# A change to a kernel

A Trainium2 kernel in raw Bass. Each change is traced through the code before it is run; then its result is given, and at the end why.

## The inputs

From the reference program:

~~~python
kernel_name = 'mk_vit_tower_d1_tok_img1024_r4_8afc2c'
~~~

The reference program's inputs, by name, type and shape:

~~~text
x: float32 [64, 3, 96, 96]
L0_tok_ln1_w: float32 [768]
L0_tok_ln1_b: float32 [768]
L0_tok_lin_w: float32 [768, 256]
L0_tok_lin_b: float32 [256]
L0_tok_ln2_w: float32 [256]
L0_tok_ln2_b: float32 [256]
L0_tok_pos_embedding: float32 [1, 37, 256]
L0_tok_cls_token: float32 [1, 1, 256]
L0_attn_Wq: float32 [256, 256]
L0_attn_bq: float32 [256]
L0_attn_Wk: float32 [256, 256]
L0_attn_bk: float32 [256]
L0_attn_Wv: float32 [256, 256]
L0_attn_bv: float32 [256]
L0_attn_Wo: float32 [256, 256]
L0_attn_bo: float32 [256]
L0_ffn_Wg: float32 [256, 1024]
L0_ffn_bg: float32 [1024]
L0_ffn_Wu: float32 [256, 1024]
L0_ffn_bu: float32 [1024]
L0_ffn_Wd: float32 [1024, 256]
L0_ffn_bd: float32 [256]
L0_ffn_Wq: float32 [256, 512]
L0_ffn_keys: float32 [4, 64, 2, 64]
L0_ffn_down_embed: float32 [1024, 256]
L0_ffn_up_embed: float32 [1024, 256]
~~~

## The kernel

This version passes the check below. Parts that the changes do not touch are left out, as marked.

~~~python
from contextlib import ExitStack
import concourse.bass as bass
from concourse import mybir
F32 = mybir.dt.float32
BF16 = mybir.dt.bfloat16
ALU = mybir.AluOpType
ACT = mybir.ActivationFunctionType
AX = mybir.AxisListType.X
B, CH, IMG, P = 64, 3, 96, 16
NP_ = (IMG // P) ** 2
S = NP_ + 1
PD = P * P * CH
D = 256
H, DK = 16, 16
G = 3
R = G * S
C = R + 1
NA = -(-B // G)
KP = PD // 128
KD = D // 128
HC = H // KD
HB = H // 4
N = B * S
NB = -(-N // 128)
F = 1024
KF = F // 128
PH, NK, RET = 4, 64, 64
NE = 1024
XR = NE // NK
T8 = 8
EPS = 1e-5
BIG = 65536.0
def late(t, n):
    return not isinstance(t, int) or t >= n
def steps(engine, body, n, ahead, behind):
    first = -ahead
    lo = 4
    hi = n - ahead
    hi -= (hi - lo) % 2
    for t in range(first, lo):
        body(t // 2, t % 2, lambda k, t=t: 0 <= t + k < n)
    with engine.Fori(lo // 2, hi // 2) as j:
        for u in (0, 1):
            body(j, u, lambda k: True)
    for t in range(hi, n + behind):
        body(t // 2, t % 2, lambda k, t=t: 0 <= t + k < n)
def tile_at(j, u, k):
    q = u + k
    return 2 * j + q, j + q // 2, q % 2
def vit_tower(nc, I, out, h1_dram):
    with ExitStack() as ctx:
        def sb(name, shape, dt=F32):
            return ctx.enter_context(nc.sbuf_tensor(name, shape, dt))
        def sem(name):
            return ctx.enter_context(nc.semaphore(name))
        ident = sb("ident", [128, 128])
        nident = sb("nident", [C, C])
        headmask = sb("headmask", [128, HC])
        lin_w = sb("lin_w", [128, KP, D])
        ln1_w = sb("ln1_w", [128, KP])
        ln1_b = sb("ln1_b", [128, KP])
        ln1_b_rep = sb("ln1_b_rep", [128, KP, C])
        lin_bias = sb("lin_bias", [C, D])
        ln2_w = sb("ln2_w", [C, D])
# ... lines 65 to 67 left out
        wk = sb("wk", [128, KD, D])
        wv = sb("wv", [128, KD, D])
        wo = sb("wo", [128, KD, D])
        bq = sb("bq", [128, KD])
# ... lines 72 to 104 left out
        h1_stored = [sem("h1_stored0"), sem("h1_stored1")]
        with ExitStack() as ca:
            def sa(name, shape, dt=F32):
                return ca.enter_context(nc.sbuf_tensor(name, shape, dt))
            def pa(name, shape):
                return ca.enter_context(nc.psum_tensor(name, shape, F32))
# ... lines 111 to 119 left out
            rstd = sa("rstd", [C, 3, 2])
            xT = sa("xT", [128, KP, C])
            y = sa("y", [C, D])
            yn = sa("yn", [C, D])
# ... lines 124 to 126 left out
            hn = sa("hn", [C, D])
            hnT = sa("hnT", [128, KD, C])
            qT = sa("qT", [128, KD, C])
            kT = sa("kT", [128, KD, C])
# ... lines 131 to 144 left out
            ps_y = pa("ps_y", [128, 512])
            ps_l = pa("ps_l", [128, 512])
            ps_o = pa("ps_o", [128, 512])
            ps_s = pa("ps_s", [128, 4, 512])
            x_loaded = [ctx.enter_context(nc.semaphore(f"x_loaded{u}")) for u in (0, 1)]
# ... lines 150 to 155 left out
            ve_ready = [ctx.enter_context(nc.semaphore(f"ve_ready{k}")) for k in range(3)]
# ... lines 157 to 162 left out
            lin_ps = sem("lin_ps")
            y_ready = sem("y_ready")
            yn_ready = sem("yn_ready")
            yw_ready = sem("yw_ready")
# ... lines 167 to 178 left out
            qexp_ready = sem("qexp_ready")
            v_ready = sem("v_ready")
            s_ps = sem("s_ps")
            max_ready = sem("max_ready")
# ... lines 183 to 190 left out
            wo_ps = sem("wo_ps")
            h1_ready = sem("h1_ready")
            block = ca.enter_context(nc.Block())
            loads_a = [
# ... lines 195 to 198 left out
                (lin_bias[:, :], I["lin_b"].to_broadcast([C, D])),
                (wq[:, :, :], I["wq"]), (wk[:, :, :], I["wk"]), (wv[:, :, :], I["wv"]),
                (wo[:, :, :], I["wo"]), (bq[:, :], I["bq"]), (bk[:, :], I["bk"]),
                (bv[:, :], I["bv"].to_broadcast([C, D])), (bo[:, :], I["bo"].to_broadcast([C, D])),
# ... lines 203 to 219 left out
            def _(sp):
                def load_x(t, j, u):
                    if late(t, 2):
                        sp.wait_ge(xn_ready, t - 1)
                    sp.dma_start(xin[:, u, :], I["x"][t, :, :]).then_inc(x_loaded[u], 16)
                def store(t, j, u):
                    sp.wait_ge(h1_ready, t + 1)
                    if isinstance(t, int) and t == NA - 1:
                        new = B - (NA - 1) * G
                        sp.dma_start(h1_dram[(B - new) * S:B * S, :],
                                     h1[R - new * S:R, u, :]).then_inc(h1_stored[u], 16)
                    else:
                        sp.dma_start(h1_dram[bass.ds(t * R, R), :], h1[0:R, u, :]).then_inc(h1_stored[u], 16)
                def body(j, u, has):
                    if has(4):
                        load_x(*tile_at(j, u, 4))
                    if has(-1):
                        store(*tile_at(j, u, -1))
# ... lines 238 to 248 left out
                sp.dma_start(sum_lhs[C:C + 4, :], mask_b[:, C:2 * C]).then_inc(mask_moved, 16)
                steps(sp, body, NA, 4, 1)
                for u in (0, 1):
                    sp.wait_ge(h1_stored[u], 16 * ((NA + 1 - u) // 2))
            @block.gpsimd
            def _(pool):
                pool.memset(ln2_w[:, :], 0.0).then_inc(pos_zero, 1)
                pool.memset(pos_add[:, :], 0.0).then_inc(pos_zero, 1)
                pool.memset(pos[:, :], 0.0).then_inc(pos_zero, 1)
                pool.memset(sum_lhs[:, :], 1.0).then_inc(const_c, 1)
                pool.memset(eps[:, :], EPS).then_inc(const_f, 1)
                pool.memset(mhalf[:, :], -0.5).then_inc(const_f, 1)
                pool.wait_ge(const_f, 2)
                pool.wait_ge(w_a, n_loads_a)
                def make_rstd(k, t, var, dst):
                    pool.tensor_tensor(ve[:, k, :], var, eps[0:C, :], ALU.add).then_inc(ve_ready[k], 1)
                    pool.wait_ge(ve_ready[k], t + 1)
                    return pool.tensor_tensor(dst, ve[:, k, :], mhalf[0:C, :], ALU.pow)
                def body(j, u, has):
                    if has(1):
                        t, _, u1 = tile_at(j, u, 1)
                        pool.wait_ge(mv2_ready, t + 1)
                        make_rstd(1, t, mv2[:, u1, 1:2], rstd[:, 1, u1:u1 + 1]).then_inc(rstd2_ready, 1)
                    if has(0):
                        t = tile_at(j, u, 0)[0]
                        for half in (0, 1):
                            heads = slice(half * H // 2, (half + 1) * H // 2)
                            pool.wait_ge(max_ready, 4 * t + 2 * half + 2)
                            pool.tensor_tensor(diag[0:C, heads, :],
                                               nident[:, :].unsqueeze(1).to_broadcast([C, H // 2, C]),
                                               mx[:, heads].unsqueeze(2).to_broadcast([C, H // 2, C]),
                                               ALU.mult).then_inc(diag_ready, 1)
                    if has(3):
                        t, _, u3 = tile_at(j, u, 3)
                        pool.wait_ge(mv1_ready, t + 1)
                        make_rstd(0, t, mv1[:, u3, 1:2], rstd[:, 0, u3:u3 + 1]).then_inc(rstd1_ready, 1)
                    if has(1):
                        t, _, u1 = tile_at(j, u, 1)
                        pool.wait_ge(mv3_ready, t + 1)
                        make_rstd(2, t, mv3[:, u1, 1:2], rstd[:, 2, u1:u1 + 1]).then_inc(rstd3_ready, 1)
                    if has(1):
                        t, _, u1 = tile_at(j, u, 1)
                        pool.wait_ge(h_ready, t + 1)
                        if late(t, 2):
                            pool.wait_ge(h1_ready, t - 1)
                        pool.tensor_tensor(hb[:, u1, :], h[:, u1, :], bo[:, :], ALU.add).then_inc(hb_ready, 1)
                steps(pool, body, NA, 3, 1)
            @block.vector
            def _(dve):
                dve.wait_ge(w_a, n_loads_a)
                dve.tensor_copy(mask_b[:, :], mask_f[:, :]).then_inc(mask_ready, 1)
                dve.tensor_copy(ln1_b_rep[:, :, :],
                                ln1_b[:, :].unsqueeze(2).to_broadcast([128, KP, C])).then_inc(rep_ready, 1)
                dve.memset(v_aug[:, :, :, :], 1.0).then_inc(rep_ready, 1)
                dve.wait_ge(bias_ps, 1)
                dve.tensor_tensor(lin_bias[:, :], ps_l[0:C, 0:D], lin_bias[:, :], ALU.add).then_inc(rep_ready, 1)
                dve.tensor_tensor(lin_w[:, :, :], lin_w[:, :, :],
                                  ln1_w[:, :].unsqueeze(2).to_broadcast([128, KP, D]),
                                  ALU.mult).then_inc(fold_ready, 1)
                dve.wait_ge(w_b, n_loads_rows)
                dve.tensor_tensor(pos_add[:, :], pos_add[:, :], pos[:, :], ALU.add).then_inc(pos_ready, 1)
                dve.wait_ge(pos_ready, 1)
                dve.tensor_copy(headmask_b[:, :, :],
                                headmask[:, :].unsqueeze(2).to_broadcast([128, HC, C])).then_inc(rep_ready, 1)
                dve.wait_ge(rep_ready, 4)
                def aggregate(ready, mv, st, done, t, u):
                    if isinstance(t, int):
                        dve.wait_ge(ready, t + 1)
                    dve.bn_aggr(mv[:, u, :], st[:, u, :]).then_inc(done, 1)
                def normaliser(t, j, u):
                    if not isinstance(t, int):
                        dve.wait_ge(st2_ready, t + 3)
                    dve.wait_ge(pv_ps, t + 1)
                    pv = ps_o[0:C, 0:H * (DK + 1)].rearrange("p (h d) -> p h d", h=H)
                    dve.reciprocal(rden[:, :], pv[:, :, DK]).then_inc(rden_ready, 1)
                def normalise(t, j, u):
                    dve.wait_ge(rden_ready, t + 1)
                    pv = ps_o[0:C, 0:H * (DK + 1)].rearrange("p (h d) -> p h d", h=H)
                    dve.tensor_tensor(o[:, :].rearrange("p (h d) -> p h d", h=H), pv[:, :, 0:DK],
                                      rden[:, :].unsqueeze(2).to_broadcast([C, H, DK]),
                                      ALU.mult).then_inc(o_ready, 1)
                def row_max(t, j, u):
                    for b in range(4):
                        dve.wait_ge(s_ps, 4 * t + b + 1)
                        dve.tensor_reduce(mx[:, b * HB:(b + 1) * HB],
                                          ps_s[0:C, b, 0:HB * C].rearrange("p (h k) -> p h k", h=HB),
                                          AX, ALU.max).then_inc(max_ready, 1)
                def residual(t, j, u):
                    dve.wait_ge(wo_ps, t + 1)
                    dve.wait_ge(hb_ready, t + 1)
                    if late(t, 2):
                        dve.wait_ge(h1_stored[u], 16 * j)
                    if not isinstance(t, int):
                        dve.wait_ge(st3_ready, t + 3)
                    dve.tensor_tensor(h1[:, u, :], ps_o[0:C, 0:D], hb[:, u, :], ALU.add).then_inc(h1_ready, 1)
                def stats1(t, j, u):
                    dve.wait_ge(x_loaded[u], 16 * (j + 1))
                    dve.bn_stats(st1[:, u, 0:6], xin[:, u, 0:PD // 2])
                    dve.bn_stats(st1[:, u, 6:12], xin[:, u, PD // 2:PD]).then_inc(st1_ready, 1)
                def norm1(t, j, u):
                    dve.wait_ge(rstd1_ready, t + 1)
                    if late(t, 2):
                        dve.wait_ge(xT_ps, t - 1)
                    dve.tensor_scalar(xn[:, u, :], xin[:, u, :], mv1[:, u, 0:1], rstd[:, 0, u:u + 1],
                                      ALU.subtract, ALU.mult).then_inc(xn_ready, 1)
                def embed(t, j, u):
                    dve.wait_ge(lin_ps, t + 1)
                    dve.tensor_tensor(y[:, :], ps_l[0:C, 0:D], lin_bias[:, :], ALU.add).then_inc(y_ready, 1)
                    dve.wait_ge(y_ready, t + 1)
                    dve.bn_stats(st2[:, u, :], y[:, :]).then_inc(st2_ready, 1)
                def layer_norm2(t, j, u):
                    dve.wait_ge(rstd2_ready, t + 1)
                    dve.tensor_scalar(yn[:, :], y[:, :], mv2[:, u, 0:1], rstd[:, 1, u:u + 1],
                                      ALU.subtract, ALU.mult).then_inc(yn_ready, 1)
                def weigh(t, j, u):
                    if not isinstance(t, int):
                        dve.wait_ge(st1_ready, t + 3)
                    dve.wait_ge(yn_ready, t + 1)
                    dve.tensor_tensor(yw[:, :], yn[:, :], ln2_w[:, :], ALU.mult).then_inc(yw_ready, 1)
                def tokens(t, j, u):
                    dve.wait_ge(yw_ready, t + 1)
                    dve.tensor_tensor(h[:, u, :], yw[:, :], pos_add[:, :], ALU.add).then_inc(h_ready, 1)
                    dve.wait_ge(h_ready, t + 1)
                    dve.bn_stats(st3[:, u, :], h[:, u, :]).then_inc(st3_ready, 1)
                def norm3(t, j, u):
                    dve.wait_ge(rstd3_ready, t + 1)
                    dve.tensor_scalar(hn[:, :], h[:, u, :], mv3[:, u, 0:1], rstd[:, 2, u:u + 1],
                                      ALU.subtract, ALU.mult).then_inc(hn_ready, 1)
                def copy_hnT(t, j, u):
                    dve.wait_ge(hnT_ps, t + 1)
                    dve.tensor_copy(hnT[:, :, :],
                                    ps_y[:, 0:KD * C].rearrange("p (k c) -> p k c", k=KD)).then_inc(hnT_ready, 1)
                def expand(t, j, u):
                    dve.wait_ge(v_ps, t + 1)
                    dve.tensor_tensor(v_aug[:, u, :, 0:DK],
                                      ps_l[0:C, 0:D].rearrange("p (h d) -> p h d", h=H),
                                      bv[:, :].rearrange("p (h d) -> p h d", h=H), ALU.add).then_inc(v_ready, 1)
                    dve.wait_ge(kb_ready, t + 1)
                    for c in range(KD):
                        i = dve.tensor_tensor(k_exp[:, c, :, :], kTb[:, c, :].unsqueeze(1).to_broadcast([128, HC, C]),
                                              headmask_b[:, :, :], ALU.mult)
                    i.then_inc(kexp_ready, 1)
                    dve.wait_ge(qk_ready, t + 1)
                    for c in range(KD):
                        i = dve.tensor_tensor(q_exp[:, c, :, :], qT[:, c, :].unsqueeze(1).to_broadcast([128, HC, C]),
                                              headmask[:, :].unsqueeze(2).to_broadcast([128, HC, C]), ALU.mult)
                    i.then_inc(qexp_ready, 1)
                def body(j, u, has):
                    t1, u1 = tile_at(j, u, 1)[::2]
                    t3, u3 = tile_at(j, u, 3)[::2]
                    if has(1):
                        embed(*tile_at(j, u, 1))
                    if has(-1):
                        normaliser(*tile_at(j, u, -1))
                    if has(1):
                        aggregate(st2_ready, mv2, st2, mv2_ready, t1, u1)
                    if has(-1):
                        normalise(*tile_at(j, u, -1))
                    if has(0):
                        row_max(*tile_at(j, u, 0))
                    if has(1):
                        layer_norm2(*tile_at(j, u, 1))
                    if has(3):
                        stats1(*tile_at(j, u, 3))
                    if has(1):
                        weigh(*tile_at(j, u, 1))
                    if has(3):
                        aggregate(st1_ready, mv1, st1, mv1_ready, t3, u3)
                    if has(1):
                        tokens(*tile_at(j, u, 1))
                    if has(-1):
                        residual(*tile_at(j, u, -1))
                    if has(1):
                        aggregate(st3_ready, mv3, st3, mv3_ready, t1, u1)
                    if has(3):
                        norm1(*tile_at(j, u, 3))
                    if has(1):
                        norm3(*tile_at(j, u, 1))
                        copy_hnT(*tile_at(j, u, 1))
                        expand(*tile_at(j, u, 1))
                steps(dve, body, NA, 3, 1)
            @block.scalar
            def _(act):
                def copy_xT(t, j, u):
                    act.wait_ge(xT_ps, t + 1)
                    if late(t, 1):
                        act.wait_ge(lin_ps, t)
                    act.activation(xT[:, 0:4, :], ps_x[:, 0:4 * C].rearrange("p (k c) -> p k c", k=4), ACT.Copy)
                    act.activation(xT[:, 4:KP, :], ps_y[:, 0:2 * C].rearrange("p (k c) -> p k c", k=2),
                                   ACT.Copy).then_inc(xT_ready, 1)
                def copy_oT(t, j, u):
                    act.wait_ge(oT_ps, t + 1)
                    act.activation(oT[:, :, :], ps_o[:, 0:KD * C].rearrange("p (k c) -> p k c", k=KD),
                                   ACT.Copy).then_inc(oT_ready, 1)
                def exp_scores(t, j, u):
                    for b in range(4):
                        act.wait_ge(st_ps, 4 * t + b + 1)
                        i = act.activation(pT[:, b * HB:(b + 1) * HB, :],
                                           ps_s[0:C, b, 0:HB * C].rearrange("p (h q) -> p h q", h=HB),
                                           ACT.Exp, scale=float(DK) ** -0.5)
                    i.then_inc(p_ready, 1)
                def copy_qk(t, j, u):
                    act.wait_ge(k_ps, t + 1)
                    if late(t, 1):
                        act.wait_ge(qexp_ready, t)
                    for c in range(KD):
                        i = act.activation(kTb[:, c, :], ps_x[:, c * C:(c + 1) * C], ACT.Identity,
                                           bias=bk[:, c:c + 1])
                    i.then_inc(kb_ready, 1)
                    for c in range(KD):
                        act.activation(kT[:, c, :], ps_x[:, c * C:(c + 1) * C], ACT.Identity,
                                       bias=bk[:, c:c + 1])
                    act.wait_ge(q_ps, t + 1)
                    for c in range(KD):
                        i = act.activation(qT[:, c, :], ps_y[:, c * C:(c + 1) * C], ACT.Identity,
                                           bias=bq[:, c:c + 1])
                    i.then_inc(qk_ready, 1)
                    act.wait_ge(qk_ready, t + 1)
                    act.activation(qTb[:, :, :], qT[:, :, :], ACT.Copy).then_inc(qb_ready, 1)
                def body(j, u, has):
                    if has(-1):
                        copy_oT(*tile_at(j, u, -1))
                    if has(2):
                        copy_xT(*tile_at(j, u, 2))
                    if has(0):
                        exp_scores(*tile_at(j, u, 0))
                    if has(1):
                        copy_qk(*tile_at(j, u, 1))
                for dst, src in loads_b:
                    act.dma_start(dst, src).then_inc(w_b2, 16)
                act.wait_ge(w_a, n_loads_a)
                steps(act, body, NA, 3, 1)
                act.wait_ge(w_b2, 16 * len(loads_b))
            @block.tensor
            def _(pe):
                pe.wait_ge(w_a, n_loads_a)
                pe.wait_ge(rep_ready, 1)
                for k in range(KP):
                    i = pe.matmul(ps_l[0:C, 0:D], ln1_b_rep[:, k, :], lin_w[:, k, :], start=k == 0, stop=k == KP - 1)
                i.then_inc(bias_ps, 1)
                pe.wait_ge(mask_moved, 16 * (H // HB + 1))
                def transpose_x(t, j, u):
                    pe.wait_ge(xn_ready, t + 1)
                    if late(t, 2):
                        pe.wait_ge(qk_ready, t - 1)
                    for k in range(KP):
                        dst = ps_x[:, k * C:(k + 1) * C] if k < 4 else ps_y[:, (k - 4) * C:(k - 3) * C]
                        i = pe.transpose(dst, xn[:, u, k * 128:(k + 1) * 128], ident[0:C, 0:C])
                    i.then_inc(xT_ps, 1)
                def transpose_o(t, j, u):
                    pe.wait_ge(o_ready, t + 1)
                    for k in range(KD):
                        i = pe.transpose(ps_o[:, k * C:(k + 1) * C], o[:, k * 128:(k + 1) * 128], ident[0:C, 0:C])
                    i.then_inc(oT_ps, 1)
                def scores_for_max(t, j, u):
                    pe.wait_ge(kexp_ready, t + 1)
                    pe.wait_ge(qb_ready, t + 1)
                    if late(t, 1):
                        pe.wait_ge(p_ready, t)
                    for b in range(4):
                        c, s0 = b // 2, (b % 2) * HB
                        pe.matmul(ps_s[0:C, b, 0:HB * C], qTb[:, c, :], k_exp[:, c, s0:s0 + HB, :],
                                  start=True, stop=False)
                        pe.matmul(ps_s[0:C, b, 0:HB * C], mask_b[:, 0:C], mask_b[:, 2 * C:2 * C + HB * C],
                                  start=False, stop=True).then_inc(s_ps, 1)
                def project_o(t, j, u):
                    pe.wait_ge(oT_ready, t + 1)
                    for k in range(KD):
                        i = pe.matmul(ps_o[0:C, 0:D], oT[:, k, :], wo[:, k, :], start=k == 0, stop=k == KD - 1)
                    i.then_inc(wo_ps, 1)
                def scores(t, j, u):
                    pe.wait_ge(qexp_ready, t + 1)
                    for b in range(4):
                        c, s0 = b // 2, (b % 2) * HB
                        pe.wait_ge(max_ready, 4 * t + b + 1)
                        pe.matmul(ps_s[0:C, b, 0:HB * C], kT[:, c, :], q_exp[:, c, s0:s0 + HB, :],
                                  start=True, stop=False)
                def transpose_hn(t, j, u, has_next):
                    if has_next:
                        pe.wait_ge(xT_ready, t + 2)
                    pe.wait_ge(hn_ready, t + 1)
                    for k in range(KD):
                        i = pe.transpose(ps_y[:, k * C:(k + 1) * C], hn[:, k * 128:(k + 1) * 128], ident[0:C, 0:C])
                    i.then_inc(hnT_ps, 1)
                def shift(t, j, u):
                    for b in range(4):
                        if b % 2 == 0:
                            pe.wait_ge(diag_ready, 2 * t + b // 2 + 1)
                        pe.matmul(ps_s[0:C, b, 0:HB * C], sum_lhs[:, :], diag[:, b * HB:(b + 1) * HB, :],
                                  start=False, stop=True).then_inc(st_ps, 1)
                def project_qkv(t, j, u):
                    pe.wait_ge(hnT_ready, t + 1)
                    for k in range(KD):
                        i = pe.matmul(ps_l[0:C, 0:D], hnT[:, k, :], wv[:, k, :], start=k == 0, stop=k == KD - 1)
                    i.then_inc(v_ps, 1)
                    for w, ps, done in ((wk, ps_x, k_ps), (wq, ps_y, q_ps)):
                        for m in range(KD):
                            for k in range(KD):
                                i = pe.matmul(ps[:, m * C:(m + 1) * C],
                                              w[:, k, m * 128:(m + 1) * 128], hnT[:, k, :],
                                              start=k == 0, stop=k == KD - 1)
                        i.then_inc(done, 1)
                def linear(t, k):
                    if k == 0:
                        pe.wait_ge(xT_ready, t + 1)
                        if late(t, 1):
                            pe.wait_ge(v_ready, t)
                        else:
                            pe.wait_ge(fold_ready, 1)
                    i = pe.matmul(ps_l[0:C, 0:D], xT[:, k, :], lin_w[:, k, :], start=k == 0, stop=k == KP - 1)
                    if k == KP - 1:
                        i.then_inc(lin_ps, 1)
                def weighted_values(t, u, n):
                    if n == 0:
                        pe.wait_ge(p_ready, t + 1)
                        pe.wait_ge(v_ready, t + 1)
                        if late(t, 1):
                            pe.wait_ge(h1_ready, t)
                    i = pe.matmul(ps_o[0:C, n * (DK + 1):(n + 1) * (DK + 1)], pT[:, n, :],
                                  v_aug[:, u, n, :], start=True, stop=True)
                    if n == H - 1:
                        i.then_inc(pv_ps, 1)
                def body(j, u, has):
                    if has(0):
                        scores_for_max(*tile_at(j, u, 0))
                    if has(-1):
                        transpose_o(*tile_at(j, u, -1))
                    if has(2):
                        transpose_x(*tile_at(j, u, 2))
                    if has(-1):
                        project_o(*tile_at(j, u, -1))
                    if has(0):
                        scores(*tile_at(j, u, 0))
                        shift(*tile_at(j, u, 0))
                    if has(1):
                        transpose_hn(*tile_at(j, u, 1), has(2))
                    t0, t2 = tile_at(j, u, 0)[0], tile_at(j, u, 2)[0]
                    if has(1):
                        project_qkv(*tile_at(j, u, 1))
                    for k in range(KP):
                        if has(2):
                            linear(t2, k)
                        if has(0):
                            for n in range(k * H // KP, (k + 1) * H // KP):
                                weighted_values(t0, u, n)
                steps(pe, body, NA, 3, 1)
        with ExitStack() as cb:
            def sbb(name, shape, dt=F32):
                return cb.enter_context(nc.sbuf_tensor(name, shape, dt))
            def pb(name, shape):
                return cb.enter_context(nc.psum_tensor(name, shape, F32))
            hx = sbb("hx", [128, 4, D])
            hxb = sbb("hxb", [128, 2, D])
            stf = sbb("stf", [128, 2, 6])
            mvf = sbb("mvf", [128, 2, 2])
            vef = sbb("vef", [128, 1])
            rstdf = sbb("rstdf", [128, 2])
            hf = sbb("hf", [128, D])
            hfT = sbb("hfT", [128, KD, 128])
            sims = sbb("sims", [128, 2, 2, PH, NK])
            gate = sbb("gate", [128, 2, KF, 128])
            gate_t = sbb("gate_t", [128, 2, KF, 128])
            upp = sbb("upp", [128, 2, KF, 128])
            act_a = sbb("act_a", [128, KF, 128])
            hid = sbb("hid", [128, KF, 128])
            de_t = sbb("de_t", [128, NE])
            silu2 = sbb("silu2", [128, NE])
            top = sbb("top", [128, 2, PH, T8])
            grid = sbb("grid", [128, PH, T8, T8])
            best = sbb("best", [128, PH, T8])
            rel = sbb("rel", [128, PH, T8])
            erel = sbb("erel", [128, PH, T8])
            neg_m = sbb("neg_m", [128, PH])
            zsum = sbb("zsum", [128, PH])
            rz = sbb("rz", [128, PH])
            pair = sbb("pair", [128, PH, XR, NK])
            epair = sbb("epair", [128, PH, XR, NK])
            picked = sbb("picked", [128, PH])
            rest = sbb("rest", [128, PH])
            restw = sbb("restw", [128, PH])
            rest1 = sbb("rest1", [128, 1])
            coef = sbb("coef", [128, 2, NE])
            wgt = sbb("wgt", [128, NE])
            wT = sbb("wT", [128, NE // 128, 128])
            res = sbb("res", [128, 2, D])
            ps_m = pb("ps_m", [128, 512])
            ps_out = pb("ps_out", [128, 512])
            ps_e = pb("ps_e", [128, 2, 512])
            ps_g = pb("ps_g", [128, 2, 512])
            ps_u = pb("ps_u", [128, 2, 512])
            names = ("w_loaded w2_ready simw_ps simw_ready h_loaded0 h_loaded1 h_loaded2 h_loaded3 "
                     "stf_ready mvf_ready vef_ready rstdf_ready hf_ready hxb_ready hfT_ps hfT_ready "
                     "sim_ps sims_ready e_ps e_tanh gate_ps up_ps gate_ready gate_t_ready up_ready "
                     "silu_ready top_ready grid_ready best_ready rel_ready negm_ready erel_ready z_ready "
                     "rz_ready pair_ready epair_ready picked_ready act_ready hid_ready coef_step "
                     "rest_ready restw_ready rest1_ready coef_ready wgt_ready wT_ps wT_ready out_ps "
                     "res_ready stored0 stored1").split()
            q = {n: cb.enter_context(nc.semaphore("b_" + n)) for n in names}
            stored = [q["stored0"], q["stored1"]]
            h_loaded = [q[f"h_loaded{i}"] for i in range(4)]
            block = cb.enter_context(nc.Block())
            def rows_at(t):
                return N - 128 if isinstance(t, int) and t == NB - 1 else t * 128
            @block.sync
            def _(sp):
                def load_h(t, j, u):
                    if late(t, 2):
                        sp.wait_ge(q["hf_ready"], t - 1)
                        sp.wait_ge(q["hxb_ready"], t - 1)
                    sp.dma_start(hx[:, u, :], h1_dram[bass.ds(rows_at(t), 128), :]).then_inc(h_loaded[u], 16)
                def store(t, j, u):
                    sp.wait_ge(q["res_ready"], t + 1)
                    new = N - (NB - 1) * 128 if isinstance(t, int) and t == NB - 1 else 128
                    sp.dma_start(out[bass.ds(rows_at(t) + 128 - new, new), :],
                                 res[128 - new:128, u, :]).then_inc(stored[u], 16)
                def body(j, u, has):
                    if has(2):
                        load_h(*tile_at(j, u, 2))
                    if has(-1):
                        store(*tile_at(j, u, -1))
                steps(sp, body, NB, 2, 1)
                for u in (0, 1):
                    sp.wait_ge(stored[u], 16 * ((NB + 1 - u) // 2))
            @block.gpsimd
            def _(pool):
                def body(j, u, has):
                    if has(1):
                        t, tj, tu = tile_at(j, u, 1)
                        pool.wait_ge(q["mvf_ready"], t + 1)
                        pool.tensor_tensor(vef[:, :], mvf[:, tu, 1:2], eps[:, :], ALU.add).then_inc(q["vef_ready"], 1)
                        pool.wait_ge(q["vef_ready"], t + 1)
                        pool.tensor_tensor(rstdf[:, tu:tu + 1], vef[:, :], mhalf[:, :],
                                           ALU.pow).then_inc(q["rstdf_ready"], 1)
                        if late(t, 2):
                            pool.wait_ge(q["res_ready"], t - 1)
                        pool.tensor_tensor(hxb[:, tu, :], hx[:, tu, :], bd[:, :], ALU.add).then_inc(q["hxb_ready"], 1)
                steps(pool, body, NB, 2, 1)
            @block.vector
            def _(dve):
                dve.tensor_scalar(bg_half[:, :], bg[:, :], 0.5, None, ALU.mult).then_inc(q["w2_ready"], 1)
                dve.wait_ge(q["simw_ps"], 1)
                dve.tensor_copy(simw[:, :, :], ps_g[:, :, :]).then_inc(q["simw_ready"], 1)
                def stats(t, j, u):
                    dve.wait_ge(h_loaded[u], 16 * (j + 1))
                    dve.bn_stats(stf[:, u, :], hx[:, u, :]).then_inc(q["stf_ready"], 1)
                def aggregate(t, j, u):
                    if isinstance(t, int):
                        dve.wait_ge(q["stf_ready"], t + 1)
                    dve.bn_aggr(mvf[:, u, :], stf[:, u, :]).then_inc(q["mvf_ready"], 1)
                def norm(t, j, u):
                    dve.wait_ge(q["rstdf_ready"], t + 1)
                    if late(t, 1):
                        dve.wait_ge(q["hfT_ps"], t)
                    dve.tensor_scalar(hf[:, :], hx[:, u, :], mvf[:, u, 0:1], rstdf[:, u:u + 1],
                                      ALU.subtract, ALU.mult).then_inc(q["hf_ready"], 1)
                def expert_silu(t, j, u):
                    if not isinstance(t, int):
                        dve.wait_ge(q["stf_ready"], t + 2)
                    dve.wait_ge(q["sims_ready"], t + 1)
                    if late(t, 1):
                        dve.wait_ge(q["wgt_ready"], t)
                    dve.wait_ge(q["e_tanh"], t + 1)
                    dve.scalar_tensor_tensor(silu2[:, :], de_t[:, :], 1.0, ps_e[:, :, :].rearrange("p a b -> p (a b)"),
                                             ALU.add, ALU.mult).then_inc(q["silu_ready"], 1)
                def top_keys(t, j, u):
                    for p in range(2):
                        for n in range(PH):
                            i = dve.max(top[:, p, n, :], sims[:, u, p, n, :])
                    i.then_inc(q["top_ready"], 1)
                def top_pairs(t, j, u):
                    dve.wait_ge(q["top_ready"], t + 1)
                    dve.tensor_tensor(grid[:, :, :, :],
                                      top[:, 0, :, :].unsqueeze(3).to_broadcast([128, PH, T8, T8]),
                                      top[:, 1, :, :].unsqueeze(2).to_broadcast([128, PH, T8, T8]),
                                      ALU.add).then_inc(q["grid_ready"], 1)
                def best_pairs(t, j, u):
                    for n in range(PH):
                        i = dve.max(best[:, n, :], grid[:, n, :, :].rearrange("p a b -> p (a b)"))
                    i.then_inc(q["best_ready"], 1)
                def relative(t, j, u):
                    dve.wait_ge(q["best_ready"], t + 1)
                    dve.tensor_scalar(neg_m[:, :], best[:, :, 0], -1.0, None, ALU.mult).then_inc(q["negm_ready"], 1)
                    dve.tensor_tensor(rel[:, :, :], best[:, :, :],
                                      best[:, :, 0:1].to_broadcast([128, PH, T8]),
                                      ALU.subtract).then_inc(q["rel_ready"], 1)
                def normaliser(t, j, u):
                    dve.wait_ge(q["erel_ready"], t + 1)
                    dve.tensor_reduce(zsum[:, :], erel[:, :, :], AX, ALU.add).then_inc(q["z_ready"], 1)
                    dve.wait_ge(q["z_ready"], t + 1)
                    dve.reciprocal(rz[:, :], zsum[:, :]).then_inc(q["rz_ready"], 1)
                def pair_sums(t, j, u, n):
                    if n == 2:
                        dve.wait_ge(q["grid_ready"], t + 1)
                    dve.tensor_tensor(pair[:, n, :, :],
                                      sims[:, u, 0, n, 0:XR].unsqueeze(2).to_broadcast([128, XR, NK]),
                                      sims[:, u, 1, n, :].unsqueeze(1).to_broadcast([128, XR, NK]),
                                      ALU.add).then_inc(q["pair_ready"], 1)
                def pick(t, j, u, n):
                    dve.wait_ge(q["epair_ready"], PH * t + n + 1)
                    dve.scalar_tensor_tensor(pair[:, n, :, :].rearrange("p a b -> p (a b)"),
                                             pair[:, n, :, :].rearrange("p a b -> p (a b)"), best[:, n, T8 - 1:T8],
                                             epair[:, n, :, :].rearrange("p a b -> p (a b)"),
                                             ALU.is_ge, ALU.mult, accum_out=picked[:, n:n + 1]).then_inc(q["picked_ready"], 1)
                def combine(t, j, u, n):
                    dve.wait_ge(q["picked_ready"], PH * t + n + 1)
                    flat = pair[:, n, :, :].rearrange("p a b -> p (a b)")
                    if n == 0:
                        dve.wait_ge(q["rz_ready"], t + 1)
                        dve.tensor_scalar(coef[:, 0, :], flat, rz[:, 0:1], None, ALU.mult).then_inc(q["coef_step"], 1)
                    else:
                        dve.wait_ge(q["coef_step"], PH * t + n)
                        dve.scalar_tensor_tensor(coef[:, n % 2, :], flat, rz[:, n:n + 1], coef[:, 1 - n % 2, :],
                                                 ALU.mult, ALU.add).then_inc(q["coef_step"], 1)
                def rest_of(t, j, u):
                    dve.wait_ge(q["picked_ready"], PH * t + PH)
                    dve.tensor_tensor(rest[:, :], zsum[:, :], picked[:, :], ALU.subtract).then_inc(q["rest_ready"], 1)
                    dve.wait_ge(q["rest_ready"], t + 1)
                    dve.tensor_tensor(restw[:, :], rest[:, :], rz[:, :], ALU.mult).then_inc(q["restw_ready"], 1)
                    dve.wait_ge(q["restw_ready"], t + 1)
                    dve.tensor_reduce(rest1[:, :], restw[:, :], AX, ALU.add).then_inc(q["rest1_ready"], 1)
                def weights(t, j, u):
                    last = (PH - 1) % 2
                    dve.wait_ge(q["rest1_ready"], t + 1)
                    dve.wait_ge(q["coef_step"], PH * (t + 1))
                    dve.tensor_tensor(coef[:, last, NE - 1:NE], coef[:, last, NE - 1:NE], rest1[:, :],
                                      ALU.add).then_inc(q["coef_ready"], 1)
                    dve.wait_ge(q["coef_ready"], t + 1)
                    dve.scalar_tensor_tensor(wgt[:, :], silu2[:, :], 0.5, coef[:, last, :],
                                             ALU.mult, ALU.mult).then_inc(q["wgt_ready"], 1)
                def mlp_a(t, j, u):
                    dve.wait_ge(q["gate_t_ready"], t + 1)
                    dve.scalar_tensor_tensor(act_a[:, :, :], gate_t[:, u, :, :], 1.0, gate[:, u, :, :],
                                             ALU.add, ALU.mult).then_inc(q["act_ready"], 1)
                def mlp_b(t, j, u):
                    dve.wait_ge(q["act_ready"], t + 1)
                    dve.wait_ge(q["up_ready"], t + 1)
                    if late(t, 1):
                        dve.wait_ge(q["out_ps"], t)
                    dve.scalar_tensor_tensor(hid[:, :, :], act_a[:, :, :], 0.5, upp[:, u, :, :],
                                             ALU.mult, ALU.mult).then_inc(q["hid_ready"], 1)
                def result(t, j, u):
                    dve.wait_ge(q["hxb_ready"], t + 1)
                    dve.wait_ge(q["out_ps"], t + 1)
                    if late(t, 2):
                        dve.wait_ge(stored[u], 16 * j)
                    dve.tensor_tensor(res[:, u, :], ps_out[:, 0:D], hxb[:, u, :], ALU.add).then_inc(q["res_ready"], 1)
# ... lines 795 to 832 left out
            def _(act):
                act.wait_ge(q["w2_ready"], 1)
                def front(t, j, u):
                    act.wait_ge(q["hfT_ps"], t + 1)
                    act.activation(hfT[:, :, :], ps_m[:, 0:D].rearrange("p (k c) -> p k c", k=KD),
                                   ACT.Copy).then_inc(q["hfT_ready"], 1)
                    act.wait_ge(q["sim_ps"], t + 1)
                    act.activation(sims[:, u, :, :, :].rearrange("p a b c -> p (a b c)"), ps_m[:, :],
                                   ACT.Copy).then_inc(q["sims_ready"], 1)
# ... lines 842 to 854 left out
                def expert_tanh(t, j, u):
                    act.wait_ge(q["e_ps"], t + 1)
                    if late(t, 1):
                        act.wait_ge(q["silu_ready"], t)
                    act.activation(de_t[:, :], ps_e[:, :, :].rearrange("p a b -> p (a b)"), ACT.Tanh,
                                   scale=0.5).then_inc(q["e_tanh"], 1)
                def exps(t, j, u):
                    act.wait_ge(q["rel_ready"], t + 1)
                    act.activation(erel[:, :, :], rel[:, :, :], ACT.Exp).then_inc(q["erel_ready"], 1)
                    act.wait_ge(q["negm_ready"], t + 1)
                    for n in range(PH):
                        act.wait_ge(q["pair_ready"], PH * t + n + 1)
                        act.activation(epair[:, n, :, :], pair[:, n, :, :], ACT.Exp,
                                       bias=neg_m[:, n:n + 1]).then_inc(q["epair_ready"], 1)
                def copy_wT(t, j, u):
                    act.wait_ge(q["wT_ps"], t + 1)
                    if late(t, 1):
                        act.wait_ge(q["out_ps"], t)
                    act.activation(wT[:, :, :].rearrange("p a b -> p (a b)"),
                                   ps_g[:, :, :].rearrange("p a b -> p (a b)"), ACT.Copy).then_inc(q["wT_ready"], 1)
                def body(j, u, has):
                    now, nxt = tile_at(j, u, 0), tile_at(j, u, 1)
                    if has(1):
                        front(*nxt)
                    if has(0):
                        exps(*now)
                    if has(1):
                        expert_tanh(*nxt)
                        gate_up(*nxt)
                    if has(0):
                        copy_wT(*now)
                steps(act, body, NB, 2, 1)
            @block.tensor
            def _(pe):
# ... lines 889 to 894 left out
                def transpose_h(t, j, u):
                    pe.wait_ge(q["hf_ready"], t + 1)
                    if late(t, 1):
                        pe.wait_ge(q["sims_ready"], t)
                    for k in range(KD):
                        i = pe.transpose(ps_m[:, k * 128:(k + 1) * 128], hf[:, k * 128:(k + 1) * 128], ident[:, :])
                    i.then_inc(q["hfT_ps"], 1)
                def similarities(t, j, u):
                    pe.wait_ge(q["hfT_ready"], t + 1)
                    for k in range(KD):
                        i = pe.matmul(ps_m[:, :], hfT[:, k, :], simw[:, k, :], start=k == 0, stop=k == KD - 1)
                    i.then_inc(q["sim_ps"], 1)
                def experts(t, j, u):
                    if late(t, 1):
                        pe.wait_ge(q["silu_ready"], t)
                    for b in range(2):
                        for k in range(KD):
                            i = pe.matmul(ps_e[:, b, :], hfT[:, k, :], down[:, k, b * 512:(b + 1) * 512],
                                          start=k == 0, stop=k == KD - 1)
                    i.then_inc(q["e_ps"], 1)
                def gate_up(t, j, u):
                    if late(t, 2):
                        pe.wait_ge(q["wT_ready"], t - 1)
                    for ps, w, done in ((ps_g, wg, q["gate_ps"]), (ps_u, wu, q["up_ps"])):
                        if ps is ps_u and late(t, 1):
                            pe.wait_ge(q["up_ready"], t)
                        for m in range(KF):
                            for k in range(KD):
                                i = pe.matmul(ps[:, m // 4, (m % 4) * 128:(m % 4 + 1) * 128],
                                              w[:, k, m * 128:(m + 1) * 128], hfT[:, k, :],
                                              start=k == 0, stop=k == KD - 1)
                        i.then_inc(done, 1)
                def mlp_out(t, j, u):
                    pe.wait_ge(q["hid_ready"], t + 1)
                    if late(t, 1):
                        pe.wait_ge(q["res_ready"], t)
                    for m in range(KF):
                        pe.matmul(ps_out[:, 0:D], hid[:, m, :], wd[:, m, :], start=m == 0, stop=False)
                def transpose_w(t, j, u, has_next):
                    pe.wait_ge(q["wgt_ready"], t + 1)
                    if has_next:
                        pe.wait_ge(q["gate_ready"], t + 2)
                    for m in range(NE // 128):
                        i = pe.transpose(ps_g[:, m // 4, (m % 4) * 128:(m % 4 + 1) * 128],
                                         wgt[:, m * 128:(m + 1) * 128], ident[:, :])
                    i.then_inc(q["wT_ps"], 1)
                def experts_out(t, j, u):
                    pe.wait_ge(q["wT_ready"], t + 1)
                    for m in range(NE // 128):
                        i = pe.matmul(ps_out[:, 0:D], wT[:, m, :], up[:, m, :], start=False, stop=m == NE // 128 - 1)
                    i.then_inc(q["out_ps"], 1)
                def body(j, u, has):
                    now, nxt = tile_at(j, u, 0), tile_at(j, u, 1)
                    if has(1):
                        transpose_h(*nxt)
                        similarities(*nxt)
                        experts(*nxt)
                        gate_up(*nxt)
                    if has(0):
                        mlp_out(*now)
                        transpose_w(*now, has(1))
                        experts_out(*now)
                steps(pe, body, NB, 2, 1)
_WEIGHTS = None
def kernel(**inputs):
# ... lines 960 to 963 left out
    def rows(w):
        return np.ascontiguousarray(w.reshape(-1, 128, w.shape[1]).transpose(1, 0, 2))
    def cols(b):
        return np.ascontiguousarray(b.reshape(-1, 128).T)
# ... lines 968 to 980 left out
    mask = np.concatenate([
        np.concatenate([ones, image_q]), np.concatenate([ones, image]),
        np.tile(np.concatenate([far, near_k]), (1, HB)), np.tile(np.concatenate([far, near_q]), (1, HB)),
    ], axis=1)
    feeds = {
# ... lines 986 to 993 left out
        "cls": a["tok_cls_token"][0], "pos": a["tok_pos_embedding"][0],
        "wq": rows(a["attn_Wq"].T), "wk": rows(a["attn_Wk"].T), "wv": rows(a["attn_Wv"].T),
        "wo": rows(a["attn_Wo"].T),
        "bq": cols(a["attn_bq"]), "bk": cols(a["attn_bk"]),
# ... lines 998 to 1006 left out
    args = {k[3:]: nc.dram_tensor(k, v.shape, F32, kind="ExternalInput").ap() for k, v in feeds.items()}
    out = nc.dram_tensor("out", (N, D), F32, kind="ExternalOutput").ap()
    h1_dram = nc.dram_tensor("h1_dram", (N, D), F32, kind="Internal").ap()
# ... lines 1010 to 1013 left out
~~~

## The check

Each version is built for the chip and then run in the instruction-level simulator with its race detector on. The run must end, and the outputs must be finite and agree with the reference within bounds. A version can fail by a data race, a semaphore race, a deadlock, NaN or inf, wrong values, a read of memory that it has not written, or a refusal by the build. The simulator fills memory that was never written with NaN and refuses most reads of bytes that still belong to an earlier tile. The race detector takes semaphore waits and drains, with what follows from them, as order. Queue order serves between TensorE's matmuls and transposes, except in the row-tile case below; on another engine it does not order a compute instruction's write after an earlier compute instruction's read, whatever the distance. It also counts as data races, when nothing orders them, two engines on one PSUM bank and 32-partition quadrant, reads included; two matmuls from different row tiles of one tiling mode into one bank and quadrant; and two Pool instructions in which different Q7 cores both read or both write the same 16 partitions, the cores being counted from each operand's start partition. A wait on an engine's compute instruction covers its earlier compute instructions. Most reads of SBUF or PSUM bytes last written under another tensor's name are refused, padding included.

## Change 1, to the kernel above

~~~diff
--- before.py
+++ after.py
@@ -381,7 +381,7 @@
                 def expand(t, j, u):
                     dve.wait_ge(v_ps, t + 1)
                     dve.tensor_tensor(v_aug[:, u, :, 0:DK],
-                                      ps_l[0:C, 0:D].rearrange("p (h d) -> p h d", h=H),
+                                      ps_o[0:C, 0:D].rearrange("p (h d) -> p h d", h=H),
                                       bv[:, :].rearrange("p (h d) -> p h d", h=H), ALU.add).then_inc(v_ready, 1)
                     dve.wait_ge(kb_ready, t + 1)
                     for c in range(KD):
@@ -538,8 +538,10 @@
                                   start=False, stop=True).then_inc(st_ps, 1)
                 def project_qkv(t, j, u):
                     pe.wait_ge(hnT_ready, t + 1)
+                    if late(t, 2):
+                        pe.wait_ge(h1_ready, t - 1)
                     for k in range(KD):
-                        i = pe.matmul(ps_l[0:C, 0:D], hnT[:, k, :], wv[:, k, :], start=k == 0, stop=k == KD - 1)
+                        i = pe.matmul(ps_o[0:C, 0:D], hnT[:, k, :], wv[:, k, :], start=k == 0, stop=k == KD - 1)
                     i.then_inc(v_ps, 1)
                     for w, ps, done in ((wk, ps_x, k_ps), (wq, ps_y, q_ps)):
                         for m in range(KD):
@@ -552,17 +554,19 @@
                     if k == 0:
                         pe.wait_ge(xT_ready, t + 1)
                         if late(t, 1):
-                            pe.wait_ge(v_ready, t)
+                            pe.wait_ge(y_ready, t)
                         else:
                             pe.wait_ge(fold_ready, 1)
                     i = pe.matmul(ps_l[0:C, 0:D], xT[:, k, :], lin_w[:, k, :], start=k == 0, stop=k == KP - 1)
                     if k == KP - 1:
                         i.then_inc(lin_ps, 1)
-                def weighted_values(t, u, n):
+                def weighted_values(t, u, n, has_next):
                     if n == 0:
                         pe.wait_ge(p_ready, t + 1)
-                        pe.wait_ge(v_ready, t + 1)
-                        if late(t, 1):
+                        if has_next:
+                            pe.wait_ge(v_ready, t + 2)
+                        else:
+                            pe.wait_ge(v_ready, t + 1)
                             pe.wait_ge(h1_ready, t)
                     i = pe.matmul(ps_o[0:C, n * (DK + 1):(n + 1) * (DK + 1)], pT[:, n, :],
                                   v_aug[:, u, n, :], start=True, stop=True)
@@ -580,17 +584,22 @@
                     if has(0):
                         scores(*tile_at(j, u, 0))
                         shift(*tile_at(j, u, 0))
+                    t0, t2 = tile_at(j, u, 0)[0], tile_at(j, u, 2)[0]
+                    if has(2):
+                        for k in (0, 1):
+                            linear(t2, k)
                     if has(1):
                         transpose_hn(*tile_at(j, u, 1), has(2))
-                    t0, t2 = tile_at(j, u, 0)[0], tile_at(j, u, 2)[0]
+                    if has(2):
+                        linear(t2, 2)
                     if has(1):
                         project_qkv(*tile_at(j, u, 1))
-                    for k in range(KP):
+                    for k in range(3, KP):
                         if has(2):
                             linear(t2, k)
                         if has(0):
-                            for n in range(k * H // KP, (k + 1) * H // KP):
-                                weighted_values(t0, u, n)
+                            for n in range((k - 3) * H // (KP - 3), (k - 2) * H // (KP - 3)):
+                                weighted_values(t0, u, n, has(1))
                 steps(pe, body, NA, 3, 1)
         with ExitStack() as cb:
             def sbb(name, shape, dt=F32):
~~~

### Trace

1. Hunks in order.
 - `expand`: the V read moves from `ps_l[0:C, 0:D]` to `ps_o[0:C, 0:D]`; still increments `v_ready`.
 - `project_qkv`: new `wait_ge(h1_ready, t - 1)` for t >= 2; the V matmuls now write `ps_o`.
 - `linear`: `v_ready >= t` becomes `y_ready >= t`; the bank stays `ps_l`.
 - `weighted_values`: gains `has_next`. With it, the wait is `v_ready >= t + 2` and nothing on `h1_ready`; without it, `v_ready >= t + 1` and `h1_ready >= t`.
 - PE `body`: `linear` k = 0, 1 go before `transpose_hn`, k = 2 before `project_qkv`, k = 3..5 after it, with the 16 heads spread over k = 3..5.

2. Constants. S = 37, R = 111, C = 112, NA = 22, KP = 6, H = 16. `steps` for PE and DVE gives t = -3..3 unrolled, `Fori` j = 2..8 (t = 4..17), then t = 18..22. Head ranges: k = 3 gives 0..4, k = 4 gives 5..9, k = 5 gives 10..15. All heads are covered once, n == 0 falls at k = 3, and n == 15 increments `pv_ps` at k = 5. Linear k runs 0,1,2,3,4,5 with start at 0 and stop at 5. Counts are intact.

3. `ps_l` users now are the bias matmuls with their DVE read, `linear`, and `embed`. For body t, `linear(t+2)` waits `y_ready >= t+2`, which `embed(t+1)` raises on the very instruction that reads `ps_l[0:C, 0:D]`. Trip -2: `linear(0)` waits `fold_ready >= 1`; that increment follows the `lin_bias` add on DVE, so the bias read is covered. Trip -1: `linear(1)` waits `y_ready >= 1` from `embed(0)`. Trip 19: `linear(21)` waits 21 from `embed(20)`. The bank is free each time. The accumulation stays open across `transpose_hn` (`ps_y`), `project_qkv` (`ps_o`, `ps_x`, `ps_y`) and the weighted values (`ps_o`). The Trainium skill's PSUM page says a first matmul clears bits only in its own bank, so no `has_written` bit of `ps_l` is lost.

4. Can V in `ps_o` land on data still to be read? In body t, `ps_o` sees `transpose_o(t-1)`, read by `copy_oT`; `project_o(t-1)` after `oT_ready`; the read in `residual(t-1)`, raising `h1_ready` to t; then V of tile t+1. `project_qkv(t+1)` waits `h1_ready >= (t+1) - 1 = t`. Exact. First use, t+1 = 0 in body -1: no earlier user. t+1 = 1 in body 0: no wait on `h1_ready`, and the earlier V(0) must have been read. `scores_for_max(0)` in the same body waits `kexp_ready >= 1`, incremented after the V add of `expand(0)` on DVE, so the wait covers it. Middle, t = 8: tile 9 waits 8, from `residual(7)`. Last, body 20: tile 21 waits 20, from `residual(19)`.

5. Can `weighted_values(t)` overwrite V(t+1) before DVE reads it? `wait_ge(v_ready, t + 2)` needs `expand(t+1)`, whose increment sits on the reading instruction. For t = 0 it waits 2; for t = 20 it waits 22. At t = 21, `has(1)` is false: `v_ready >= 22` and `h1_ready >= 21`, the latter from `residual(20)` in DVE body 21. With `has_next` the dropped `h1_ready >= t` was already waited in `project_qkv(t+1)` for t >= 1; at t = 0 it would be zero. Closed.

6. After the weighted values, `transpose_o(t)` in body t+1 waits `o_ready >= t+1`. That follows `normalise(t)`, and the `reciprocal` read is earlier on DVE. V(t+1) was gone before the weighted values began. No engine shares the bank with PE unordered; V is read by DVE only, ACT reads `ps_o` only in `copy_oT`, bounded by `oT_ready`.

7. `v_aug[:, u]`: `expand(t+1)` writes the half that `weighted_values(t-1)` read. It waits `v_ps >= t+2`, issued on PE after those matmuls in queue order, and matmuls complete in order per the Trainium skill's TensorE page. `weighted_values(t)` reads the other half, whose writer `expand(t)` is covered by the larger `v_ready` value.

8. The weaker wait in `linear` could have carried other orders. DVE's `embed(t+1)` writes single-buffered `y`, which `layer_norm2(t)` and `bn_stats` of `embed(t)` read earlier on DVE; queue order alone does not serve. Formerly `lin_ps` carried `v_ready >= t+1` from `expand(t)`. Is there still a chain? `embed(t+1)` waits `lin_ps >= t+2`, raised by `linear(t+1)` k = 5 in body t-1. That matmul now follows `project_qkv(t)`, which waits `hnT_ready >= t+1`, incremented by `copy_hnT(t)`, later on DVE than `layer_norm2(t)`. The chain holds; for `embed(1)`, `linear(1)` k = 5 in body -1 follows the wait `hnT_ready >= 1`. For `embed(21)`, it follows `project_qkv(20)`.

9. The same chain covers `yn`: `layer_norm2(t+1)` overwrites what `weigh(t)` read, and `yw`: `weigh(t+1)` overwrites what `tokens(t)` read; both readers precede `copy_hnT(t)`. What runs after `copy_hnT(t)` is `expand(t)`, reading `ps_o`, `bv`, `kTb`, `qT`, `headmask` and `headmask_b`, none of which later DVE work writes. ACT overwrites `kTb` and `qT` only after `qexp_ready`. PE overwrites of `ps_o` are in steps 4 and 5. No order is lost there.

10. `xT` and `ps_y`: early `linear(t+2)` waits `xT_ready >= t+3`, from `copy_xT(t+2)`. `copy_xT` waits `lin_ps >= T` before overwriting, still the last k. `transpose_hn(t+1)` keeps its own `xT_ready >= t+3`. In the trips where `has(2)` is false, tile 21's `xT` reads ended in body 19. Q matmuls write `ps_y` after `hnT_ready`, which covers `copy_hnT`'s read; `transpose_x` keeps `qk_ready >= t-1` in its own argument.

11. Deadlock. PE body t `linear` k = 0 needs ACT `copy_xT(t+2)`: that follows `copy_oT(t-1)` (needs `transpose_o(t-1)`, already issued) and waits `lin_ps >= t+2`, from body t-1. It also needs `embed(t+1)`, the first DVE work of body t, with `lin_ps >= t+2` again from body t-1. The preceding DVE work, `expand(t)`, needs `v_ps` and `copy_qk(t)`, both fed by PE body t-1. `project_qkv(t+1)` needs `residual(t-1)`: it waits `wo_ps >= t`, already issued, and `hb_ready` from an earlier Pool trip. DVE reaches `copy_hnT(t+1)` only after that residual, so `hnT_ready` already implies the new wait.

12. `weighted_values(t)` needs `expand(t+1)`'s V add. It needs only `v_ps >= t+2`, already issued, and its increment precedes the `kb_ready` wait. `norm1(t+3)` before it waits `xT_ps >= t+2`, from body t-1, and `rstd1_ready`, whose Pool trip needs `max_ready` of tile t and `mv1_ready`, both earlier on DVE. `p_ready >= t+1` needs `shift(t)`, already issued. No cycle. Trip -1 resolves as well: `linear(1)` needs `embed(0)` and `copy_xT(1)`, both needing only `linear(0)` from trip -2.

13. Operands: `ps_o` is [128, 512], so 0:256 fits one bank. DVE takes one PSUM input, fp32, with `bv` in SBUF. Partitions 0..111, columns 0..255 are fully written under the name `ps_o` before the read. All PE operands start at partition 0, so no new row tile arises. Semaphores only grow and each keeps one incrementing engine.

14. Weighing. The riskiest access is the V matmul into `ps_o` between the residual read and the weighted values; `pe.wait_ge(h1_ready, t - 1)` and `pe.wait_ge(v_ready, t + 2)` close its two sides. The subtlest one, the rewrite of `y`, is closed by the `hnT_ready` wait ahead of linear k = 3..5. No printed line shows a fault, so the forecast is a pass.

Verdict before the run: it passes the check (chance of passing: 92 in 100).

### Result

The version passed the check.

## Why change 1 passed

A near version failed with a data race:

~~~text
PsumBankConflict: PSUM bank conflict (core 0): PE WRITE(ps_o) and the earlier DVE READ(ps_o) both use PSUM bank 3, partitions 0-31, and nothing orders them: the earlier instruction is DVE instruction #576 and engine PE is only synchronized with DVE instructions through #575.
Prior Instruction I-970 : DVE TensorTensor wait:S[h1_stored0]>=160 out=[dt.float32@h1_set:[[512, 112], [1, 256]]] in=[dt.float32@ps_o_set:[[512, 112], [1, 256]], dt.float32@hb_set:[[512, 112], [1, 256]]] op=AluOpType.add  update:S[h1_ready]++1
[cut]
~~~

From that version to this one:

~~~diff
--- before.py
+++ after.py
@@ -564,5 +564,9 @@
                     if n == 0:
                         pe.wait_ge(p_ready, t + 1)
-                        pe.wait_ge(v_ready, t + 2 if has_next else t + 1)
+                        if has_next:
+                            pe.wait_ge(v_ready, t + 2)
+                        else:
+                            pe.wait_ge(v_ready, t + 1)
+                            pe.wait_ge(h1_ready, t)
                     i = pe.matmul(ps_o[0:C, n * (DK + 1):(n + 1) * (DK + 1)], pT[:, n, :],
                                   v_aug[:, u, n, :], start=True, stop=True)
~~~

The place that could break most easily is the last tile, where `weighted_values` writes `ps_o` and no next V follows. For t = 0..20, `v_ready >= t + 2` shows that `expand(t+1)` has read V. `project_qkv(t+1)` has also waited on `hnT_ready`, raised by `copy_hnT(t+1)`, which DVE runs after `residual(t-1)` in the same body.

At t = 21 there is no such `project_qkv`. `v_ready >= 22` comes from `expand(21)` at the end of DVE body 20, while `residual(20)` reads `ps_o` in body 21. The line that orders this read before the write is `pe.wait_ge(h1_ready, t)`, that is `h1_ready >= 21`, in the branch without a next tile.

The near version had only `pe.wait_ge(v_ready, t + 2 if has_next else t + 1)`. Its message names a DVE TensorTensor that reads `ps_o` and `hb`, raises `h1_ready` and waits `h1_stored0 >= 160`. That is 16 * 10, so j = 10, u = 0: `residual(20)`. The PE write is cut from the message; likely it is the first matmul of `weighted_values(21)`.

The deciding rule is in the message and the PSUM page: a PE write and a DVE read of one bank and quadrant must be ordered.

On a chip. No chip run of this version is shown, and a pass in the simulator leaves that open.

The trace in hindsight. The forecast was right. Step 5 decided it: at t = 21 it gives `h1_ready >= 21`, "from `residual(20)` in DVE body 21", the exact order missing in the near version. Steps 4 and 6 close the other `ps_o` handovers, and step 8 correctly finds the chain through `hnT_ready` that still protects `y`.

Step 12 is false in saying `embed(0)` and `copy_xT(1)` are "both needing only `linear(0)` from trip -2". `copy_xT(1)` also waits `xT_ps >= 2`, from `transpose_x(1)` in PE body -1. That transpose is issued before `linear(1)`, so there is still no cycle.

The pass settles, for the simulator, the doubts about deadlock and about `y`, `yn` and `yw`.

To carry over. When a PSUM bank gains a user in a software pipeline and a wait is made conditional on a next tile, check the last trip separately: list the bank's last reader on the other engine and find the wait that covers it once the next tile's work is gone.
